# A small GpSimd scratch write after each block's gathers in the neighbour-sum and message-sum phases

A Trainium2 kernel in raw Bass, reviewed for correctness before it was run.

## The reference

~~~python
import numpy as np
import jax
import jax.numpy as jnp
def _softmax(x, axis=-1):
    return jax.nn.softmax(x, axis=axis)
def _gelu(x):
    return jax.nn.gelu(x, approximate=True)
def _silu(x):
    return jax.nn.silu(x)
def _sigmoid(x):
    return jax.nn.sigmoid(x)
def _layernorm(x, axis=-1, eps=1e-05):
    m = jnp.mean(x, axis=axis, keepdims=True)
    v = jnp.var(x, axis=axis, keepdims=True)
    return (x - m) / jnp.sqrt(v + eps)
def _scatter_add(tgt, idx, src, axis=0):
    return tgt.at[idx].add(src)
def _segment_sum(src, seg, n):
    return jax.ops.segment_sum(src, seg, n)
kernel_name = 'mk_gnn_ffn_d2_gnn_r32_20dd61'
def setup_inputs(seed: int=0):
    np.random.seed(seed)
    _w = jnp.asarray
    def _rec_inputs():
        import jax
        import jax.numpy as jnp
        _gk = jax.random.key(seed)
        x = -0.0002117 + 1 * jax.random.normal(jax.random.fold_in(_gk, 1), (3125, 256), jnp.float32)
        _s = jax.random.randint(jax.random.fold_in(_gk, 2), (25000,), 0, 3125, jnp.int32)
        _d = jax.random.randint(jax.random.fold_in(_gk, 3), (25000,), 0, 3125, jnp.int32)
        _loop = jnp.arange(3125, dtype=jnp.int32)
        src = jnp.concatenate([_s, _d, _loop])
        dst = jnp.concatenate([_d, _s, _loop])
        _o = jnp.argsort(dst, stable=True)
        src = src[_o]
        dst = dst[_o]
        edge_attr_4 = 0.00117183 + 1.0004 * jax.random.normal(jax.random.fold_in(_gk, 12), (53125, 4), jnp.float32)
        edge_attr_8 = -0.000615933 + 0.999959 * jax.random.normal(jax.random.fold_in(_gk, 13), (53125, 8), jnp.float32)
        node_vec1 = jax.random.uniform(jax.random.fold_in(_gk, 14), (3125, 1), jnp.float32, 0.0, 1)
        return (x, src, dst, edge_attr_4, edge_attr_8, node_vec1)
    x, src, dst, edge_attr_4, edge_attr_8, node_vec1 = _rec_inputs()
    def _L0_gnn_setup():
        import jax, jax.numpy as jnp
        import numpy as np
        N = 3125
        E = 50000
        D = 256
        BN_EPS = 1e-05
        key = jax.random.key(seed)
        ks = jax.random.split(key, 6)
        node_feats = jax.random.normal(ks[0], (N, D), dtype=jnp.float32)
        src = jax.random.randint(ks[1], (E,), 0, N, dtype=jnp.int64)
        dst = jax.random.randint(ks[2], (E,), 0, N, dtype=jnp.int64)
        eps = jnp.zeros((1,), dtype=jnp.float32)
        W1 = jax.random.normal(ks[3], (D, 2 * D), dtype=jnp.float32) * (1.0 / np.sqrt(D))
        b1 = jnp.zeros((2 * D,), dtype=jnp.float32)
        W2 = jax.random.normal(ks[4], (2 * D, D), dtype=jnp.float32) * (1.0 / np.sqrt(2 * D))
        b2 = jnp.zeros((D,), dtype=jnp.float32)
        gamma = jnp.ones((D,), dtype=jnp.float32)
        beta = jnp.zeros((D,), dtype=jnp.float32)
        return {'node_feats': node_feats, 'src': src, 'dst': dst, 'eps': eps, 'W1': W1, 'b1': b1, 'W2': W2, 'b2': b2, 'gamma': gamma, 'beta': beta}
    _L0_gnn_all = _L0_gnn_setup()
    _L0_gnn_in = {k: v for k, v in _L0_gnn_all.items() if k in ('eps', 'W1', 'b1', 'W2', 'b2', 'gamma', 'beta')}
    del _L0_gnn_all
    def _L0_ffn_setup():
        import jax, jax.numpy as jnp
        import numpy as np
        B, S, H, F, E, K = (8, 128, 256, 512, 16, 2)
        EPS = 1e-05
        key = jax.random.key(seed)
        ks = jax.random.split(key, 9)
        sc = 0.02
        return {'x': jax.random.normal(ks[0], (B, S, H), dtype=jnp.float32), 'gate_w': jax.random.normal(ks[1], (H, E), dtype=jnp.float32) * sc, 'gate_b': jnp.zeros((E,), dtype=jnp.float32), 'w1': jax.random.normal(ks[2], (E, H, F), dtype=jnp.float32) * sc, 'b1': jnp.zeros((E, F), dtype=jnp.float32), 'w2': jax.random.normal(ks[3], (E, F, H), dtype=jnp.float32) * sc, 'b2': jnp.zeros((E, H), dtype=jnp.float32), 'gamma': jnp.ones((H,), dtype=jnp.float32), 'beta': jnp.zeros((H,), dtype=jnp.float32)}
    _L0_ffn_all = _L0_ffn_setup()
    _L0_ffn_in = {k: v for k, v in _L0_ffn_all.items() if k in ('gate_w', 'gate_b', 'w1', 'b1', 'w2', 'b2', 'gamma', 'beta')}
    del _L0_ffn_all
    def _L1_gnn_setup():
        import jax, jax.numpy as jnp
        import numpy as np
        import math
        N = 30000
        E = 18750
        MUL = 64
        NES = 8
        FCN = 64
        NUM_NEIGHBORS = 20.0
        SILU_NORM = 1.679
        INV_SQRT3 = 1.0 / math.sqrt(3.0)
        def _split(x):
            return (x[:, :MUL], x[:, MUL:].reshape(-1, MUL, 3))
        key = jax.random.key(seed)
        ks = jax.random.split(key, 16)
        inp = {'node_input': jax.random.normal(ks[0], (N, 4 * MUL), jnp.float32), 'node_attr': jnp.ones((N, 1), jnp.float32), 'edge_src': jax.random.randint(ks[1], (E,), 0, N), 'edge_dst': jax.random.randint(ks[2], (E,), 0, N), 'edge_attr': jax.random.normal(ks[3], (E, 4), jnp.float32), 'edge_scalars': jax.random.normal(ks[4], (E, NES), jnp.float32), 'sc_w0': jax.random.normal(ks[5], (MUL, MUL), jnp.float32), 'sc_w1': jax.random.normal(ks[6], (MUL, MUL), jnp.float32), 'lin1_w0': jax.random.normal(ks[7], (MUL, MUL), jnp.float32), 'lin1_w1': jax.random.normal(ks[8], (MUL, MUL), jnp.float32), 'fc_w1': jax.random.normal(ks[9], (NES, FCN), jnp.float32), 'fc_w2': jax.random.normal(ks[10], (FCN, 4 * MUL), jnp.float32), 'lin2_w00': jax.random.normal(ks[11], (MUL, MUL), jnp.float32), 'lin2_w01': jax.random.normal(ks[12], (MUL, MUL), jnp.float32), 'lin2_w10': jax.random.normal(ks[13], (MUL, MUL), jnp.float32), 'lin2_w11': jax.random.normal(ks[14], (MUL, MUL), jnp.float32)}
        return inp
    _L1_gnn_all = _L1_gnn_setup()
    _L1_gnn_in = {k: v for k, v in _L1_gnn_all.items() if k in ('sc_w0', 'sc_w1', 'lin1_w0', 'lin1_w1', 'fc_w1', 'fc_w2', 'lin2_w00', 'lin2_w01', 'lin2_w10', 'lin2_w11')}
    del _L1_gnn_all
    def _L1_ffn_setup():
        import jax, jax.numpy as jnp
        import numpy as np
        C = 256
        HID = 1024
        E = 8
        TEMP = 1.0
        key = jax.random.key(seed)
        ks = jax.random.split(key, 7)
        x = jax.random.normal(ks[0], (8, 512, C), dtype=jnp.float32)
        W1 = jax.random.normal(ks[1], (C, HID), dtype=jnp.float32) * 0.02
        b1 = jnp.zeros((HID,), dtype=jnp.float32)
        Wg = jax.random.normal(ks[2], (HID, E), dtype=jnp.float32) * 0.02
        bg = jnp.zeros((E,), dtype=jnp.float32)
        Wd = jax.random.normal(ks[3], (E, HID, C), dtype=jnp.float32) * 0.02
        bd = jnp.zeros((E, C), dtype=jnp.float32)
        return {'x': x, 'W1': W1, 'b1': b1, 'Wg': Wg, 'bg': bg, 'Wd': Wd, 'bd': bd}
    _L1_ffn_all = _L1_ffn_setup()
    _L1_ffn_in = {k: v for k, v in _L1_ffn_all.items() if k in ('W1', 'b1', 'Wg', 'bg', 'Wd', 'bd')}
    del _L1_ffn_all
    return {'x': x, 'src': src, 'dst': dst, 'edge_attr_4': edge_attr_4, 'edge_attr_8': edge_attr_8, 'node_vec1': node_vec1, 'L0_gnn_eps': _L0_gnn_in['eps'], 'L0_gnn_W1': _L0_gnn_in['W1'], 'L0_gnn_b1': _L0_gnn_in['b1'], 'L0_gnn_W2': _L0_gnn_in['W2'], 'L0_gnn_b2': _L0_gnn_in['b2'], 'L0_gnn_gamma': _L0_gnn_in['gamma'], 'L0_gnn_beta': _L0_gnn_in['beta'], 'L0_ffn_gate_w': _L0_ffn_in['gate_w'], 'L0_ffn_gate_b': _L0_ffn_in['gate_b'], 'L0_ffn_w1': _L0_ffn_in['w1'], 'L0_ffn_b1': _L0_ffn_in['b1'], 'L0_ffn_w2': _L0_ffn_in['w2'], 'L0_ffn_b2': _L0_ffn_in['b2'], 'L0_ffn_gamma': _L0_ffn_in['gamma'], 'L0_ffn_beta': _L0_ffn_in['beta'], 'L1_gnn_sc_w0': _L1_gnn_in['sc_w0'], 'L1_gnn_sc_w1': _L1_gnn_in['sc_w1'], 'L1_gnn_lin1_w0': _L1_gnn_in['lin1_w0'], 'L1_gnn_lin1_w1': _L1_gnn_in['lin1_w1'], 'L1_gnn_fc_w1': _L1_gnn_in['fc_w1'], 'L1_gnn_fc_w2': _L1_gnn_in['fc_w2'], 'L1_gnn_lin2_w00': _L1_gnn_in['lin2_w00'], 'L1_gnn_lin2_w01': _L1_gnn_in['lin2_w01'], 'L1_gnn_lin2_w10': _L1_gnn_in['lin2_w10'], 'L1_gnn_lin2_w11': _L1_gnn_in['lin2_w11'], 'L1_ffn_W1': _L1_ffn_in['W1'], 'L1_ffn_b1': _L1_ffn_in['b1'], 'L1_ffn_Wg': _L1_ffn_in['Wg'], 'L1_ffn_bg': _L1_ffn_in['bg'], 'L1_ffn_Wd': _L1_ffn_in['Wd'], 'L1_ffn_bd': _L1_ffn_in['bd']}
def reference(x, src, dst, edge_attr_4, edge_attr_8, node_vec1, L0_gnn_eps, L0_gnn_W1, L0_gnn_b1, L0_gnn_W2, L0_gnn_b2, L0_gnn_gamma, L0_gnn_beta, L0_ffn_gate_w, L0_ffn_gate_b, L0_ffn_w1, L0_ffn_b1, L0_ffn_w2, L0_ffn_b2, L0_ffn_gamma, L0_ffn_beta, L1_gnn_sc_w0, L1_gnn_sc_w1, L1_gnn_lin1_w0, L1_gnn_lin1_w1, L1_gnn_fc_w1, L1_gnn_fc_w2, L1_gnn_lin2_w00, L1_gnn_lin2_w01, L1_gnn_lin2_w10, L1_gnn_lin2_w11, L1_ffn_W1, L1_ffn_b1, L1_ffn_Wg, L1_ffn_bg, L1_ffn_Wd, L1_ffn_bd):
    import jax
    import jax.numpy as jnp
    def _L0_gnn_ref(node_feats, src, dst, eps, W1, b1, W2, b2, gamma, beta):
        import jax, jax.numpy as jnp
        import numpy as np
        N = 3125
        E = 50000
        D = 256
        BN_EPS = 1e-05
        n = node_feats.shape[0]
        neigh = jax.ops.segment_sum(node_feats[src], dst, num_segments=n)
        h = (1.0 + eps) * node_feats + neigh
        h = jax.nn.relu(h @ W1 + b1) @ W2 + b2
        mean = jnp.mean(h, axis=0)
        var = jnp.mean(jnp.square(h - mean), axis=0)
        h = (h - mean) * jax.lax.rsqrt(var + BN_EPS) * gamma + beta
        return h
    def _L0_ffn_ref(x, gate_w, gate_b, w1, b1, w2, b2, gamma, beta):
        import jax, jax.numpy as jnp
        import numpy as np
        B, S, H, F, E, K = (8, 128, 256, 512, 16, 2)
        EPS = 1e-05
        gate_logits = x @ gate_w + gate_b
        topk_vals, topk_idx = jax.lax.top_k(gate_logits, K)
        topk_w = jax.nn.softmax(topk_vals, axis=-1)
        h = jax.nn.relu(jnp.einsum('bsh,ehf->bsef', x, w1) + b1)
        expert_out = jnp.einsum('bsef,efh->bseh', h, w2) + b2
        sel = jnp.take_along_axis(expert_out, topk_idx[:, :, :, None], axis=2)
        moe = jnp.sum(topk_w[..., None] * sel, axis=2)
        y = x + moe
        mu = jnp.mean(y, axis=-1, keepdims=True)
        var = jnp.var(y, axis=-1, keepdims=True)
        return (y - mu) / jnp.sqrt(var + EPS) * gamma + beta
    def _L1_gnn_ref(node_input, node_attr, edge_src, edge_dst, edge_attr, edge_scalars, sc_w0, sc_w1, lin1_w0, lin1_w1, fc_w1, fc_w2, lin2_w00, lin2_w01, lin2_w10, lin2_w11):
        import jax, jax.numpy as jnp
        import numpy as np
        import math
        N = 30000
        E = 18750
        MUL = 64
        NES = 8
        FCN = 64
        NUM_NEIGHBORS = 20.0
        SILU_NORM = 1.679
        INV_SQRT3 = 1.0 / math.sqrt(3.0)
        def _split(x):
            return (x[:, :MUL], x[:, MUL:].reshape(-1, MUL, 3))
        n = node_input.shape[0]
        inv_mul = 1.0 / math.sqrt(MUL)
        x0, x1 = _split(node_input)
        a = node_attr
        s0 = x0 @ sc_w0 * a * inv_mul
        s1 = jnp.einsum('nuc,uv->nvc', x1, sc_w1) * a[:, :, None] * inv_mul
        y0 = x0 @ lin1_w0 * a * inv_mul
        y1 = jnp.einsum('nuc,uv->nvc', x1, lin1_w1) * a[:, :, None] * inv_mul
        h = jax.nn.silu(edge_scalars @ fc_w1 * (1.0 / math.sqrt(NES))) * SILU_NORM
        w = h @ fc_w2 * (1.0 / math.sqrt(FCN))
        w_a, w_b, w_c, w_d = (w[:, :MUL], w[:, MUL:2 * MUL], w[:, 2 * MUL:3 * MUL], w[:, 3 * MUL:])
        xg0 = y0[edge_src]
        xg1 = y1[edge_src]
        ea0 = edge_attr[:, :1]
        ea1 = edge_attr[:, 1:4]
        mid0 = w_a * xg0 * ea0
        mid1 = w_b * jnp.einsum('euc,ec->eu', xg1, ea1) * INV_SQRT3
        mid2 = (w_c * xg0)[:, :, None] * ea1[:, None, :]
        mid3 = (w_d * ea0)[:, :, None] * xg1
        mids = jnp.concatenate([mid0, mid1, mid2.reshape(-1, 3 * MUL), mid3.reshape(-1, 3 * MUL)], axis=1)
        agg = jax.ops.segment_sum(mids, edge_dst, num_segments=n)
        agg = agg * (1.0 / math.sqrt(NUM_NEIGHBORS))
        z0a = agg[:, :MUL]
        z0b = agg[:, MUL:2 * MUL]
        z1a = agg[:, 2 * MUL:5 * MUL].reshape(n, MUL, 3)
        z1b = agg[:, 5 * MUL:].reshape(n, MUL, 3)
        inv2 = 1.0 / math.sqrt(2 * MUL)
        o0 = (z0a @ lin2_w00 + z0b @ lin2_w01) * a * inv2
        o1 = (jnp.einsum('nuc,uv->nvc', z1a, lin2_w10) + jnp.einsum('nuc,uv->nvc', z1b, lin2_w11)) * a[:, :, None] * inv2
        c_s = math.sin(math.pi / 8.0)
        c_x = math.cos(math.pi / 8.0)
        out0 = c_s * s0 + c_x * o0
        out1 = c_s * s1 + c_x * o1
        return jnp.concatenate([out0, out1.reshape(n, 3 * MUL)], axis=1)
    def _L1_ffn_ref(x, W1, b1, Wg, bg, Wd, bd):
        import jax, jax.numpy as jnp
        import numpy as np
        C = 256
        HID = 1024
        E = 8
        TEMP = 1.0
        orig_shape = x.shape
        xf = x.reshape(-1, orig_shape[-1])
        H = jax.nn.gelu(xf @ W1 + b1, approximate=False)
        probs = jax.nn.softmax((H @ Wg + bg) / TEMP, axis=-1)
        assign = jnp.argmax(probs, axis=-1)
        out = jnp.zeros_like(xf)
        for e in range(Wd.shape[0]):
            y = H @ Wd[e] + bd[e]
            sel = (assign == e)[:, None]
            out = out + jnp.where(sel, probs[:, e:e + 1] * y, 0.0)
        return out.reshape(orig_shape)
    x = x + _L0_gnn_ref(_layernorm(x, axis=-1), src, dst, L0_gnn_eps, L0_gnn_W1, L0_gnn_b1, L0_gnn_W2, L0_gnn_b2, L0_gnn_gamma, L0_gnn_beta)
    x = x + _L0_ffn_ref(_layernorm(x, axis=-1)[None], L0_ffn_gate_w, L0_ffn_gate_b, L0_ffn_w1, L0_ffn_b1, L0_ffn_w2, L0_ffn_b2, L0_ffn_gamma, L0_ffn_beta)[0]
    x = x + _L1_gnn_ref(_layernorm(x, axis=-1), node_vec1, src, dst, edge_attr_4, edge_attr_8, L1_gnn_sc_w0, L1_gnn_sc_w1, L1_gnn_lin1_w0, L1_gnn_lin1_w1, L1_gnn_fc_w1, L1_gnn_fc_w2, L1_gnn_lin2_w00, L1_gnn_lin2_w01, L1_gnn_lin2_w10, L1_gnn_lin2_w11)
    x = x + _L1_ffn_ref(_layernorm(x, axis=-1)[None], L1_ffn_W1, L1_ffn_b1, L1_ffn_Wg, L1_ffn_bg, L1_ffn_Wd, L1_ffn_bd)[0]
    return x
_drawn_inputs = setup_inputs
def setup_inputs(seed=0):
    import zlib
    import numpy as np
    out = dict(_drawn_inputs(seed))
    spreads = {'L0_gnn_b1': (0.0, 0.526),
     'L0_gnn_b2': (0.0, 0.8),
     'L0_gnn_gamma': (1.0, 0.2),
     'L0_gnn_beta': (0.0, 0.1),
     'L0_ffn_gate_b': (0.0, 0.275),
     'L0_ffn_b1': (0.0, 0.8),
     'L0_ffn_b2': (0.0, 0.1),
     'L0_ffn_gamma': (1.0, 0.2),
     'L0_ffn_beta': (0.0, 0.1),
     'L1_ffn_b1': (0.0, 0.8),
     'L1_ffn_bg': (0.0, 0.8),
     'L1_ffn_bd': (0.0, 0.8)}
    factors = {'L1_ffn_W1': 6.468, 'L1_ffn_Wg': 6.558, 'L1_ffn_Wd': 7.798}
    for name, (base, spread) in spreads.items():
        noise = np.random.default_rng([zlib.crc32(name.encode()), seed]).standard_normal(out[name].shape)
        drawn = base * np.exp(spread * noise) if base else spread * noise
        out[name] = jnp.asarray(drawn.astype(out[name].dtype))
    for name, factor in factors.items():
        out[name] = (out[name] * factor).astype(out[name].dtype)
    return out
~~~

## The kernel before

This version passed the check below.

Parts that the change does not touch are left out, as marked.

~~~python
from contextlib import ExitStack
import math
import concourse.bass as bass
from concourse import mybir
N, D = 3125, 256
E = 53125
P = 125
T = N // P
G = 5
NG = T // G
W = G * P
CUTS = [(0, 313), (313, W)]
SPANS = [(0, 112), (112, P)]
EC = E // P
ER = 25
EG = EC // ER
REC = 16
TAIL = 256
KC = 2
SB = KC * 128
NB = -(-E // SB)
NPAIR = NB + T - 1
HALVES = [(0, 128), (128, NB - 128)]
LANES = 256
WREC = D + 4
TOK = 128
EPS = 1e-5
MAGIC = 12582912.0
VALS = 128 * 6 + 800
OFF = 128 * 6
MUL = 64
INV_MUL = 1.0 / math.sqrt(MUL)
SILU_NORM = 1.679
C_S, C_X = math.sin(math.pi / 8.0), math.cos(math.pi / 8.0)
F32, BF16, I32, U32 = mybir.dt.float32, mybir.dt.bfloat16, mybir.dt.int32, mybir.dt.uint32
ALU, ACT, AX = mybir.AluOpType, mybir.ActivationFunctionType, mybir.AxisListType
ds = bass.ds
GNN_B1, GNN_B2, GNN_GAMMA, GNN_BETA, FFN0_B1, FFN1_B1 = 0, 4, 6, 8, 10, 74
VEC_ROWS = 82
GIN_HID = 512
class Kept:
    pass
HR = 6
class Phase:
# ... lines 45 to 57 left out
    def sb(self, name, shape, dt=F32):
        return self.ctx.enter_context(self.nc.sbuf_tensor(f"{self.name}_{name}", shape, dt))
    def ps(self, name, shape, dt=F32):
        return self.ctx.enter_context(self.nc.psum_tensor(f"{self.name}_ps_{name}", shape, dt))
    def sem(self, name):
        self.taken.append(self.nc.alloc_semaphore(f"{self.name}_{name}"))
# ... lines 64 to 97 left out
def prepare(nc, k):
    BG = T * EG
    CW = 17
# ... lines 101 to 417 left out
                chain(dve.tensor_scalar(out, x, 1.0 / size, (off + 0.5) / size - 0.5, ALU.mult, ALU.add))
                chain(dve.tensor_scalar(out, out, MAGIC, None, ALU.add))
                chain(dve.tensor_scalar(out, out, MAGIC, None, ALU.subtract))
            start = tile_start
            chain(dve.memset(start[:, 0:1], 0.0))
            chain(dve.memset(start[:, T:T + 1], float(E)))
            chain(dve.memset(dshift[:, :], 0.0))
            dve.wait_ge(counted, 1)
            chain(dve.tensor_reduce(start[:, 1:T], ps_count[:, :, :], AX.X, ALU.add))
            whole(at_b[:, :], start[:, :], SB, 0.0)
            whole(before_b[:, :], start[:, :], SB, -1.0)
            chain(dve.tensor_tensor(some[:, :], start[:, 1:T + 1], start[:, 0:T], ALU.is_gt))
            chain(dve.tensor_tensor(pairs_n[:, :], before_b[:, 1:T + 1], at_b[:, 0:T], ALU.subtract))
            chain(dve.scalar_tensor_tensor(pairs_n[:, :], pairs_n[:, :], 1.0, some[:, :], ALU.add, ALU.mult))
            chain(dve.tensor_copy(pair_end[:, 0, :], pairs_n[:, :]))
            side, gap = 0, 1
            while gap < T:
                chain(dve.tensor_copy(pair_end[:, 1 - side, 0:gap], pair_end[:, side, 0:gap]))
                chain(dve.tensor_tensor(pair_end[:, 1 - side, gap:T], pair_end[:, side, gap:T], pair_end[:, side, 0:T - gap], ALU.add))
                side, gap = 1 - side, 2 * gap
            end = pair_end[:, side, :]
            chain(dve.tensor_tensor(shift[:, :], pairs_n[:, :], end, ALU.subtract))
            chain(dve.tensor_tensor(shift[:, :], shift[:, :], at_b[:, 0:T], ALU.add))
            chain(dve.tensor_tensor(dshift[:, 0:T - 1], shift[:, 1:T], shift[:, 0:T - 1], ALU.subtract))
            lanes = lane[:, :].unsqueeze(2).to_broadcast([128, 2, T])
            chain(dve.tensor_tensor(cmp[:, :, :], lanes, end.unsqueeze(1).to_broadcast([128, 2, T]), ALU.is_ge))
            chain(dve.tensor_reduce(col[:, 0, :], cmp[:, :, :], AX.X, ALU.add))
            chain(dve.tensor_tensor(cmp[:, :, :], cmp[:, :, :], dshift[:, :].unsqueeze(1).to_broadcast([128, 2, T]), ALU.mult))
            chain(dve.tensor_reduce(col[:, 1, :], cmp[:, :, :], AX.X, ALU.add))
            chain(dve.tensor_tensor(col[:, 1, :], col[:, 1, :], lane[:, :], ALU.add))
            for q in range(2):
                for c in range(2):
                    dve.tensor_copy(wide[:, q, c, :], col[:, q, c:c + 1].to_broadcast([128, 128])).then_inc(wide_made, 1)
            statistics(0)
            statistics(1)
            scales(0)
            dve.wait_ge(rows_ready, 1)
            chain(dve.tensor_copy(block_row[:, :], ps_wide[:, 256:512]))
            for h in range(2):
                dve.tensor_scalar(chosen[:, h, :], block_row[:, 0:NPAIR], lane[:, h:h + 1], None, ALU.is_equal).then_inc(chosen_made, 1)
            statistics(2)
            scales(1)
            statistics(3)
            scales(2)
            statistics(4)
            scales(3)
            dve.wait_ge(chosen_made, 2)
            chain(dve.tensor_copy(tile_row[:, :], ps_wide[:, 0:256]))
            chain(dve.tensor_scalar(k.pair_tile[0:1, :], tile_row[0:1, 0:NPAIR], float(T - 1), None, ALU.min))
            chain(dve.tensor_scalar(block_row[0:1, 0:NPAIR], block_row[0:1, 0:NPAIR], float(NB - 1), None, ALU.min))
            chain(dve.tensor_scalar(k.pair_need[0:1, :], block_row[0:1, 0:NPAIR], 1.0, None, ALU.add))
            scales(4)
            dve.wait_ge(blocks_ready, 1)
            dve.tensor_copy(k.block_src[:, :, :].rearrange("p n u -> p u n"), ps_block[:, :, 0:NB])
            dve.wait_ge(field_ready, 1)
            dve.scalar_tensor_tensor(k.pair_dst[:, :, :].rearrange("p n u -> p u n"),
                                     tile_row[:, 0:NPAIR].unsqueeze(1).to_broadcast([128, KC, NPAIR]), float(-P),
                                     ps_two[1][:, :, :], ALU.mult, ALU.add)
            dve.wait_ge(loaded, 16 * vec_loads)
            dve.tensor_scalar(k.eps[:, :], k.eps[:, :], 1.0, None, ALU.add).then_inc(cols_made, 1)
            dve.wait_ge(cols_ready, 1)
            dve.tensor_copy(k.cols[:, :], ps_tot[:, 0:VEC_ROWS]).then_inc(cols_made, 1)
def sum_neighbours(nc, k, m):
    RING, OB, ZB, WB, RB = 32, 4, 3, 2, 6
    LAG = 4
    AHEAD = RING - T
    assert LAG < AHEAD
    QB = 4
    NW = NB // QB
    assert NW * QB == NB and NPAIR >= NB
    with Phase(nc, "sum") as ph:
        got = m.w2[:, :, :, :].rearrange("p e c d -> p (e c d)").rearrange("p (r u d) -> p r u d", r=RING, u=KC)
        onehot = [ph.sb(f"onehot{b}", [128, KC, P]) for b in range(OB)]
        fc1, fc2_raw, fc2 = ph.sb("fc1", [128, QB, 128]), ph.sb("fc2_raw", [128, 4, MUL]), ph.sb("fc2", [128, KC, 4, MUL])
        rec = [ph.sb(f"rec{b}", [128, QB, KC, REC]) for b in range(RB)]
        attr_t = [ph.sb(f"attr_t{b}", [128, 128]) for b in range(2)]
        hid = [ph.sb(f"hid{b}", [128, QB, 128]) for b in range(2)]
        wide = [ph.sb(f"wide{b}", [128, QB, KC, WREC]) for b in range(2)]
        ps_sum = [ph.ps(f"sum{b}", [128, D]) for b in range(ZB)]
        ps_lanes = ph.ps("lanes", [128, P])
        lanes_made = ph.sem("lanes_made")
        ps_e = ph.ps("e", [128, QB, 128])
        ps_w = [ph.ps(f"w{b}", [128, KC, D]) for b in range(WB)]
        ps_t = ph.ps("t", [128, 128])
        got_in, blocks_in = ph.sems("got_in", RING), ph.sem("blocks_in")
        summed, added, masked = ph.sem("summed"), ph.sem("added"), ph.sem("masked")
        fc1_zero, fc_in, fc2_made = ph.sem("fc1_zero"), ph.sem("fc_in"), ph.sem("fc2_made")
        rec_in, stored = ph.sems("rec_in", RB), ph.sems("stored", 2)
        turned, kept, hid_sum, hid_made, w_sum, w_kept = (
            ph.sem(x) for x in ("turned", "kept", "hid_sum", "hid_made", "w_sum", "w_kept"))
        ph.taken.append(k.recs_stored)
        node_in = ph.sem("node_in")
        block = ph.ctx.enter_context(nc.Block())
        @block.sync
        def _(sp):
            def load(g):
                sp.dma_start(rec[g % RB][:, :, :, :].rearrange("p b u w -> p b (u w)"),
                             k.recs[g * QB * SB:(g + 1) * QB * SB, :].rearrange("(b p u) w -> p b (u w)", b=QB, u=KC))\
                  .then_inc(rec_in[g % RB], 16)
            for u in range(2):
                sp.dma_start(fc2_raw[64 * u:64 * u + 64, :, :].rearrange("p k v -> p (k v)"), k.L1_gnn_fc_w2).then_inc(fc_in, 16)
            sp.wait_ge(k.recs_stored, 48)
            for g in range(RB):
                load(g)
            sp.wait_ge(fc1_zero, 1)
            for b in range(QB):
                for u in range(KC):
                    at = 32 * b + REC * u
                    sp.dma_start(fc1[at:at + 8, b, 64 * u:64 * u + 64], k.L1_gnn_fc_w1).then_inc(fc_in, 16)
            for g in range(NW):
                sp.wait_ge(w_kept, QB * (g + 1))
                sp.dma_start(k.edge_w[g * QB * SB:(g + 1) * QB * SB, :].rearrange("(b p u) w -> p b (u w)", b=QB, u=KC),
                             wide[g % 2][:, :, :, :].rearrange("p b u w -> p b (u w)")).then_inc(stored[g % 2], 16)
                if g + RB < NW:
                    load(g + RB)
            with nc.allow_non_contiguous_dma(reason="3125 single words, once"):
                for a, b in SPANS:
                    sp.dma_start(k.node_a[a:b, :], k.node_vec1.rearrange("(t p) o -> p (t o)", p=P)[a:b, :]).then_inc(node_in, 16)
            sp.wait_ge(node_in, 32)
            sp.dma_start(k.gin_w1[:, :, :], k.L0_gnn_W1.rearrange("(c p) h -> p c h", p=128)).then_inc(k.gin_w_in, 16)
            sp.dma_start(k.gin_w2[:, :, :], k.L0_gnn_W2.rearrange("(c p) h -> p c h", p=128)).then_inc(k.gin_w_in, 16)
            sp.dma_start(k.gate_w[:, :, :], k.L0_ffn_gate_w.rearrange("(c p) e -> p c e", p=128)).then_inc(k.gin_w_in, 16)
            for b in range(2):
                sp.wait_ge(stored[b], 16 * (NW // 2))
        @block.gpsimd
        def _(pool):
            def arrived(b):
                pool.wait_ge(got_in[b % RING], (b // RING + 1) * 16 * KC)
                pool.sem_inc(blocks_in, 1)
            for b in range(NB):
                if b > AHEAD:
                    pool.wait_ge(summed, b - AHEAD)
                for u in range(KC):
                    pool.indirect_dma_start(
                        got[:, (b + 1) % RING, u, :], None, k.xn_dram,
                        bass.IndirectOffsetOnAxis(ap=k.block_src[:, b, u:u + 1].bitcast(U32), axis=0)).then_inc(got_in[b % RING], 16)
                if b >= LAG:
                    arrived(b - LAG)
            for b in range(NB - LAG, NB):
                arrived(b)
        @block.tensor
        def _(pe):
            def turn(g):
                pe.wait_ge(rec_in[g % RB], 16 * (g // RB + 1))
                if g >= 1:
                    pe.wait_ge(kept, g)
                pe.transpose(ps_t[:, :], rec[g % RB][:, :, :, :].rearrange("p b u w -> p (b u w)"), k.ident[:, :])\
                  .then_inc(turned, 1)
            def first_layer(g):
                pe.wait_ge(kept, g + 1)
                if g >= 1:
                    pe.wait_ge(hid_made, g)
                for b in range(QB):
                    last = pe.matmul(ps_e[:, b, :], fc1[:, b, :], attr_t[g % 2][:, :],
                                     start=True, stop=True)
                last.then_inc(hid_sum, 1)
            def second_layer(g, b):
                q = g * QB + b
                pe.wait_ge(hid_made, g + 1)
                if q >= WB:
                    pe.wait_ge(w_kept, q - WB + 1)
                pe.matmul(ps_w[q % WB][:, :, :].rearrange("p u d -> p (u d)"), hid[g % 2][:, b, :],
                          fc2[:, :, :, :].rearrange("p u k v -> p (u k v)"), start=True, stop=True).then_inc(w_sum, 1)
            pe.matmul(ps_lanes[:, :], k.onesf[0:1, :], k.iota[0:1, 0:P], start=True, stop=True).then_inc(lanes_made, 1)
            pe.wait_ge(fc_in, 16 * 10)
            pe.wait_ge(fc2_made, 8)
            turn(0)
            turn(1)
            first_layer(0)
            for n in range(NPAIR):
                need = pe.value_load(k.pair_need[0:1, n:n + 1], min_val=1, max_val=NB)
                pe.wait_ge(blocks_in, need)
                pe.wait_ge(masked, n + 1)
                for u in range(KC):
                    last = pe.matmul(ps_sum[n % ZB][0:P, :], onehot[n % OB][:, u, :],
                                     got[:, ds(need % RING, 1), u, :].rearrange("p o d -> p (o d)"),
                                     start=(u == 0), stop=(u == KC - 1))
                last.then_inc(summed, 1)
                g, b = n // QB, n % QB
                if g < NW:
                    if b == 0 and g + 2 < NW:
                        turn(g + 2)
                    if b == 2 and g + 1 < NW:
                        first_layer(g + 1)
                    second_layer(g, b)
        @block.scalar
        def _(act):
            def keep(g):
                act.wait_ge(turned, g + 1)
                act.activation(attr_t[g % 2][:, :], ps_t[:, :], ACT.Copy).then_inc(kept, 1)
            def silu(g):
                act.wait_ge(hid_sum, g + 1)
                act.activation(hid[g % 2][:, :, :], ps_e[:, :, :], ACT.Silu, scale=1.0 / math.sqrt(8)).then_inc(hid_made, 1)
            def keep_weights(g, b):
                q = g * QB + b
                to, r = wide[g % 2], rec[g % RB]
                if b == 0:
                    if g >= 2:
                        act.wait_ge(stored[g % 2], 16 * (g // 2))
                    act.activation(to[:, :, :, D:WREC], r[:, :, :, 9:13], ACT.Copy)
                act.wait_ge(w_sum, q + 1)
                for u in range(KC):
                    act.activation(to[:, b, u, 0:128], ps_w[q % WB][:, u, 0:128], ACT.Copy, scale=r[:, b, u, 8:9])
                act.activation(to[:, b, :, 128:D], ps_w[q % WB][:, :, 128:D], ACT.Copy).then_inc(w_kept, 1)
            act.wait_ge(fc_in, 16 * 10)
            act.wait_ge(fc1_zero, 2)
            for at, (which, factor) in enumerate([(0, 1.0), (3, 1.0), (1, 1.0 / math.sqrt(3.0)), (2, 1.0)]):
                for u in range(KC):
                    act.activation(fc2[64 * u:64 * u + 64, u, at, :], fc2_raw[64 * u:64 * u + 64, which, :], ACT.Copy,
                                   scale=SILU_NORM / 8.0 * factor).then_inc(fc2_made, 1)
            keep(0)
            keep(1)
            silu(0)
            for g in range(NW):
                for b in range(QB):
                    keep_weights(g, b)
                    if b == 0 and g + 2 < NW:
                        keep(g + 2)
                    if b == 2 and g + 1 < NW:
                        silu(g + 1)
        @block.vector
        def _(dve):
# ... lines 640 to 656 left out
def gin_and_route(nc, k, m):
    HC = GIN_HID // 128
    GROUPS = [range(i * G, i * G + G) for i in range(NG)]
    with Phase(nc, "gin") as ph:
# ... lines 661 to 672 left out
        logit, score = ph.sb("logit", [128, T, m.n]), ph.sb("score", [128, T, m.n])
        first, rest, down = ph.sb("first", [128, T, m.n]), ph.sb("rest", [128, T, m.n]), ph.sb("down", [128, m.n])
        best, place = ph.sb("best", [128, 2, T]), ph.sb("place", [128, T])
        diff, ratio, den = ph.sb("diff", [128, T]), ph.sb("ratio", [128, T]), ph.sb("den", [128, T])
# ... lines 677 to 681 left out
        BB, XB = len(back), len(ps_x)
# ... lines 683 to 702 left out
        def _(dve):
# ... lines 704 to 772 left out
            chain(dve.tensor_copy(picks[:, 0, :, :], first[0:P, :, :]))
            chain(dve.scalar_tensor_tensor(rest[0:P, :, :], first[0:P, :, :], -3.0e38, logit[0:P, :, :], ALU.mult, ALU.add))
            best_of(dve, chain, rest[0:P, :, :], best[0:P, 1, :], score[0:P, :, :], place[0:P, :], picks[:, 1, :, :], m.n, down[0:P, :])
            dve.tensor_tensor(diff[0:P, :], best[0:P, 1, :], best[0:P, 0, :], ALU.subtract).then_inc(diff_made, 1)
            dve.wait_ge(ratio_made, 1)
# ... lines 778 to 907 left out
class Experts:
    def __init__(self, nc, ctx, name, n, picks, hid, last=False):
# ... lines 910 to 913 left out
        def sb(what, shape, dt=F32):
            return ctx.enter_context(nc.sbuf_tensor(f"{name}_{what}", shape, dt))
# ... lines 916 to 920 left out
        self.bias_in = nc.alloc_semaphore(f"{name}_bias_in")
        self.wide = hid + D + 1 if last else D + 2
        self.rows = nc.dram_tensor(f"{name}_rows", [N, self.wide], F32, kind="Internal").ap()
        if not last:
            self.pick1 = sb("pick1", [128, self.blocks])
            self.raw_in = nc.alloc_semaphore(f"{name}_raw_in")
            self.results = nc.dram_tensor(f"{name}_results", [picks * N + self.blocks * TOK, D], F32, kind="Internal").ap()
    def hold_weights(self, nc, ctx):
        self.bias = ctx.enter_context(nc.sbuf_tensor(f"{self.name}_bias", [128, self.n, D], F32))
    def hold_table(self, nc, ctx):
        self.table_raw = ctx.enter_context(nc.sbuf_tensor(f"{self.name}_table_raw", [128, 2, 2, 128], F32))
def pick_slots(nc, k, m, bias_dram):
# ... lines 933 to 938 left out
    BY_ACT = 20 if m.picks == 2 else 12
    HEAD, STEP = 8, 5
# ... lines 941 to 1114 left out
def run_experts(nc, k, m, w1_dram, bias_row, function, beta=None):
    HC = m.hid // 128
    S, R, LEAD = 4, 8, 6
    with Phase(nc, f"{m.name}_run") as ph:
# ... lines 1119 to 1123 left out
        HB = HC // 4
# ... lines 1125 to 1284 left out
def combine_table(nc, k, m):
    TB, XB, YB = 3, 4, 3
# ... lines 1287 to 1417 left out
                    act.activation(to[:, MUL:D].rearrange("p (c u) -> p c u", c=3), vectors_apart(x), ACT.Identity, bias=shift, scale=rstd)\
                       .then_inc(xs_made, 1)
            def keep(t):
                act.wait_ge(turned, t + 1)
                if t >= XB:
                    act.wait_ge(made, t - XB + 1)
                act.activation(x_t[t % XB][:, :, :], ps_t[t % TB][:, :, 0:P], ACT.Copy).then_inc(kept, 1)
            def scale(t):
                i, j = t // G, t % G
                act.wait_ge(made, t + 1)
                if j == 0 and i >= 2:
                    act.wait_ge(stored[i % 2], 32 * (i // 2))
                    act.wait_ge(added, 2 * (i - 1))
                act.activation(ys[i % 2][0:P, j, :, :], ps_ys[t % YB][0:P, :, :], ACT.Copy, scale=k.node_a[0:P, t:t + 1]).then_inc(y_made, 1)
            z_sqrt(0)
            x_sqrt(0)
            z_sqrt(1)
            for i in range(NG):
                normalise(i)
                for j in range(G):
                    keep(i * G + j)
                    if j >= 1:
                        scale(i * G + j - 1)
                    if j == 3 and i + 1 < NG:
                        x_sqrt(i + 1)
                scale(i * G + G - 1)
                if i + 2 < NG:
                    z_sqrt(i + 2)
        @block.tensor
        def _(pe):
            def turn(t):
                pe.wait_ge(xs_made, 2 * t + 2)
                if t >= TB:
                    pe.wait_ge(kept, t - TB + 1)
                for q in range(2):
                    last = pe.transpose(ps_t[t % TB][:, q, 0:P], xs[t // G % 2][0:P, t % G, q * 128:(q + 1) * 128], k.ident[0:P, 0:P])
                last.then_inc(turned, 1)
            def products(t):
                pe.wait_ge(kept, t + 1)
                if t >= YB:
                    pe.wait_ge(y_made, t - YB + 1)
                for q in range(2):
                    last = pe.matmul(ps_ys[t % YB][0:P, :, q * 128:(q + 1) * 128], x_t[t % XB][:, q, :], w[:, q, :, :], start=True, stop=True)
                last.then_inc(made, 1)
            turn(0)
            turn(1)
            pe.wait_ge(w_made, 2)
            for t in range(T):
                if t + 2 < T and (t + 2) % G >= 2:
                    turn(t + 2)
                products(t)
                if t + 1 < T and (t + 1) % G == 0:
                    turn(t + 1)
                    turn(t + 2)
def sum_messages(nc, k):
    RING, LAG = 32, 3
    assert NB % 2 == 0
    AHEAD = RING - T
    assert LAG + 2 < AHEAD
    RS, MB, ZB, XB = 4, 4, 6, 3
    LAST = NPAIR // 2 - 3
    assert LAST % RS == LAST % MB == 1 and LAST % XB == 2
    CH = 2 * KC
    NST = NPAIR // 2
    assert NST * 2 == NPAIR
    with Phase(nc, "msg") as ph:
        FACTOR = C_X / math.sqrt(20.0) / math.sqrt(2 * MUL)
        raw, raw_zero, raw_in = k.up_w, ph.sem("raw_zero"), ph.sem("raw_in")
        got = ph.sb("got", [128, RING, KC, 4, MUL])
        lent, used = k.x_sb[:, G:T, :].rearrange("p t d -> p (t d)"), [0]
        def borrow(n):
            used[0] += n
            return lent[:, used[0] - n:used[0]]
        w = [borrow(CH * WREC).rearrange("p (c d) -> p c d", c=CH) if b == 1 else ph.sb(f"w{b}", [128, CH, WREC])
             for b in range(RS)]
        plain = [borrow(CH * P).rearrange("p (c w) -> p c w", c=CH) if b == 1 else ph.sb(f"plain{b}", [128, CH, P])
                 for b in range(MB)]
        scaled = [borrow(3 * CH * P).rearrange("p (x c w) -> p x c w", x=3, c=CH) if b == 1 else ph.sb(f"scaled{b}", [128, 3, CH, P])
                  for b in range(MB)]
        prod = [borrow(CH * 8 * MUL).rearrange("p (c k v) -> p c k v", c=CH, k=8) if b == 2 else ph.sb(f"prod{b}", [128, CH, 8, MUL])
                for b in range(XB)]
        ph.taken.append(k.x_put)
        ps_z = [ph.ps(f"z{b}", [128, 8, MUL]) for b in range(ZB)]
        ps_lanes, lanes_made, rest_zero = ph.ps("lanes", [128, P]), ph.sem("lanes_made"), ph.sem("rest_zero")
        w_in, got_in, blocks_in = ph.sems("w_in", RS), ph.sems("got_in", RING), ph.sem("blocks_in")
        masked, scaled_made, made, summed, added = (
            ph.sem(x) for x in ("masked", "scaled_made", "made", "summed", "added"))
        block = ph.ctx.enter_context(nc.Block())
        @block.sync
        def _(sp):
            for s in range(NST):
                if s >= RS:
                    sp.wait_ge(made, s - RS + 1)
                    sp.wait_ge(scaled_made, s - RS + 1)
                if s == 1:
                    sp.wait_ge(k.x_put, 32 * (NG - 1))
                for h in range(2):
                    n = 2 * s + h
                    need = sp.value_load(k.pair_need[0:1, n:n + 1], min_val=1, max_val=NB)
                    sp.dma_start(w[s % RS][:, KC * h:KC * h + KC, :].rearrange("p u w -> p (u w)"),
                                 k.edge_w[ds((need - 1) * SB, SB), :].rearrange("(p u) w -> p (u w)", u=KC)).then_inc(w_in[s % RS], 16)
            sp.wait_ge(raw_zero, 1)
            w00, w01, w10, w11 = k.L1_gnn_lin2_w00, k.L1_gnn_lin2_w01, k.L1_gnn_lin2_w10, k.L1_gnn_lin2_w11
            for q, (wa, wb) in enumerate([(w00, w11), (w11, w11), (w01, w10), (w10, w10)]):
                sp.dma_start(raw[0:MUL, q, 0:MUL], wa).then_inc(raw_in, 16)
                sp.dma_start(raw[MUL:128, q, MUL:128], wb).then_inc(raw_in, 16)
            sp.wait_ge(summed, LAST + 1)
            for i in range(1, NG):
                for a, b in SPANS:
                    sp.dma_start(k.x_sb[a:b, i * G:i * G + G, :], k.x_dram[i * W:i * W + W, :].rearrange("(j p) d -> p j d", p=P)[a:b, :, :])\
                      .then_inc(k.x_back[i], 16)
        @block.gpsimd
        def _(pool):
            def arrived(first, second):
                for b in (first, second):
                    pool.wait_ge(got_in[b % RING], (b // RING + 1) * 16 * KC)
                pool.sem_inc(blocks_in, 2)
            for b in range(NB):
                if b > AHEAD:
                    pool.wait_ge(made, (b - AHEAD + 1) // 2)
                for u in range(KC):
                    pool.indirect_dma_start(
                        got[:, (b + 1) % RING, u, :, :].rearrange("p k v -> p (k v)"), None, k.y_dram,
                        bass.IndirectOffsetOnAxis(ap=k.block_src[:, b, u:u + 1].bitcast(U32), axis=0)).then_inc(got_in[b % RING], 16)
                if b % 2 == 1 and b >= 3:
                    arrived(b - 3, b - 2)
            arrived(NB - 2, NB - 1)
        @block.scalar
        def _(act):
            rest = k.agg[:, T // 2:T, :].rearrange("p t d -> p (t d)")
            act.activation(rest, k.ident[:, 0:1].to_broadcast([128, (T - T // 2) * 2 * D]), ACT.Copy, scale=0.0).then_inc(rest_zero, 1)
            for s in range(NST):
                act.wait_ge(masked, s + 1)
                act.wait_ge(w_in[s % RS], 32 * (s // RS + 1))
                if s >= MB:
                    act.wait_ge(summed, s - MB + 1)
                for c in range(CH):
                    for x in range(3):
                        last = act.activation(scaled[s % MB][:, x, c, :], plain[s % MB][:, c, :], ACT.Copy,
                                              scale=w[s % RS][:, c, D + x:D + x + 1])
                last.then_inc(scaled_made, 1)
        @block.tensor
        def _(pe):
            pe.matmul(ps_lanes[:, :], k.onesf[0:1, :], k.iota[0:1, 0:P], start=True, stop=True).then_inc(lanes_made, 1)
            for s in range(NST):
                pe.wait_ge(scaled_made, s + 1)
                pe.wait_ge(made, s + 1)
                if s >= ZB // 2:
                    pe.wait_ge(added, 1 + 2 * (s - ZB // 2 + 1))
                mask, by, p = plain[s % MB], scaled[s % MB], prod[s % XB]
                for h in range(2):
                    z = ps_z[(2 * s + h) % ZB]
                    for u in range(KC):
                        c = KC * h + u
                        pe.matmul(z[0:P, 0:4, :], mask[:, c, :], p[:, c, 0:4, :], start=(u == 0), stop=False, skip_group_check=True)
                    for x in range(3):
                        for u in range(KC):
                            c = KC * h + u
                            last = pe.matmul(z[0:P, 4:6 + x:1 + x, :], by[:, x, c, :], p[:, c, 4 + x:8:3 - x, :],
                                             start=False, stop=(x == 2 and u == KC - 1), skip_group_check=True)
                last.then_inc(summed, 1)
        @block.vector
        def _(dve):
            def mask(s):
                if s == 1:
                    dve.wait_ge(k.x_put, 32 * (NG - 1))
                if s >= MB:
                    dve.wait_ge(summed, s - MB + 1)
                dve.tensor_tensor(plain[s % MB][:, :, :], ps_lanes[:, :].unsqueeze(1).to_broadcast([128, CH, P]),
                                  k.pair_dst[:, 2 * s:2 * s + 2, :].rearrange("p n u -> p (n u)").unsqueeze(2)
                                  .to_broadcast([128, CH, P]), ALU.is_equal).then_inc(masked, 1)
            def place(n):
                return dve.value_load(k.pair_need[0:1, n:n + 1], min_val=1, max_val=NB)
            def products(s, need):
                p = prod[s % XB]
                v = w[s % RS][:, :, 0:D].rearrange("p c (k v) -> p c k v", v=MUL)
                dve.wait_ge(w_in[s % RS], 32 * (s // RS + 1))
                dve.wait_ge(blocks_in, need[1])
                if s >= XB:
                    dve.wait_ge(summed, s - XB + 1)
                for h in range(2):
                    y = got[:, ds(need[h] % RING, 1), :, :, :].rearrange("p o u k v -> p (o u) k v")
                    at = slice(KC * h, KC * h + KC)
                    dve.tensor_tensor(p[:, at, 0:8:7, :], v[:, at, 0:4:3, :], y[:, :, 0:1, :].to_broadcast([128, KC, 2, MUL]), ALU.mult)
                    for q in (1, 2):
                        last = dve.tensor_tensor(p[:, at, 3 * q - 2:3 * q + 1, :], v[:, at, q:q + 1, :].to_broadcast([128, KC, 3, MUL]),
                                                 y[:, :, 1:4, :], ALU.mult)
                last.then_inc(made, 1)
            def add_sum(n, tile):
                if n % 2 == 0:
                    dve.wait_ge(summed, n // 2 + 1)
                dve.wait_ge(added, 1 + n)
                if n == 0:
                    dve.wait_ge(rest_zero, 1)
                dve.tensor_tensor(row(k.agg, tile), ps_z[n % ZB][0:P, :, :].rearrange("p k v -> p (k v)"), row(k.agg, tile), ALU.add)\
                   .then_inc(added, 1)
            dve.memset(raw[:, :, :], 0.0).then_inc(raw_zero, 1)
            dve.wait_ge(lanes_made, 1)
            dve.memset(k.agg[:, 0:T // 2, :], 0.0).then_inc(added, 1)
            mask(0)
            need = [place(0), place(1)]
            for s in range(NST + 3):
                if s + 1 < NST:
                    mask(s + 1)
                if s < NST:
                    products(s, need)
                if s >= 3:
                    first, second = 2 * s - 6, 2 * s - 5
                    tile = [dve.value_load(k.pair_tile[0:1, n:n + 1], min_val=0, max_val=T - 1) for n in (first, second)]
                if s + 1 < NST:
# ... lines 1628 to 1637 left out
def update_and_route(nc, k, m):
    UB = 3
    HC = m.hid // 128
    H2, HB = 2 * HC, 2
    GROUPS = [range(i * G, i * G + G) for i in range(NG)]
    with Phase(nc, "route1") as ph:
        QS, QW = 4, 32
# ... lines 1645 to 1917 left out
def run_second_experts(nc, k, m):
    HC = m.hid // 128
    S, R, LEAD = 4, 6, 4
    X, PROB = m.hid, m.hid + D
# ... lines 1922 to 2000 left out
_NAMES = ['x', 'src', 'dst', 'edge_attr_4', 'edge_attr_8', 'node_vec1', 'L0_gnn_eps', 'L0_gnn_W1', 'L0_gnn_b1',
# ... lines 2002 to 2006 left out
def build(nc, inputs, out, stop=99):
# ... lines 2008 to 2015 left out
    with ExitStack() as ctx:
        def sb(name, shape, dt=F32):
            return ctx.enter_context(nc.sbuf_tensor(name, shape, dt))
# ... lines 2019 to 2038 left out
        def dram(name, shape, dt=F32):
            return nc.dram_tensor(name, shape, dt, kind="Internal").ap()
# ... lines 2041 to 2043 left out
        k.recs_stored = nc.alloc_semaphore("recs_stored")
        k.gin_w_in = nc.alloc_semaphore("gin_w_in")
# ... lines 2046 to 2049 left out
        k.x_put = nc.alloc_semaphore("x_put")
        with ExitStack() as held:
            k.xn_sb = held.enter_context(nc.sbuf_tensor("xn0", [128, T, D], F32))
# ... lines 2053 to 2055 left out
            m.w2_in = nc.alloc_semaphore("ffn0_w2_in")
            with nc.sbuf_tensor("ffn0_w2", [128, m.n, m.hid // 128, D], F32) as m.w2:
                with nc.sbuf_tensor("agg0", [128, T, D], F32) as k.agg, nc.sbuf_tensor("gin_w1", [128, 2, GIN_HID], F32) as k.gin_w1, \
                        nc.sbuf_tensor("gin_w2", [128, GIN_HID // 128, D], F32) as k.gin_w2, nc.sbuf_tensor("gate_w", [128, 2, 16], F32) as k.gate_w:
# ... lines 2060 to 2070 left out
        with ExitStack() as held:
            k.agg = held.enter_context(nc.sbuf_tensor("agg1", [128, T, 2 * D], F32))
            k.up_w = held.enter_context(nc.sbuf_tensor("up_w", [128, 4, 128], F32))
            k.x_back = [nc.alloc_semaphore(f"x_back{i}") for i in range(NG)]
            sum_messages(nc, k)
            m = Experts(nc, held, "ffn1", 8, 1, 1024, last=True)
            k.wd = held.enter_context(nc.sbuf_tensor("wd", [128, m.n, m.hid // 128, D], F32))
            k.wd_in = nc.alloc_semaphore("wd_in")
            k.row_stored = [nc.alloc_semaphore(f"row_stored{r}") for r in range(HR)]
# ... lines 2080 to 2083 left out
def kernel(**inputs):
# ... lines 2085 to 2090 left out
    for name in _NAMES:
        a = _np.ascontiguousarray(inputs[name])
        arrays[f"in_{name}"] = a
        aps.append(nc.dram_tensor(f"in_{name}", a.shape, _mybir.dt.from_np(a.dtype), kind="ExternalInput").ap())
    out = nc.dram_tensor("out_0", (N, D), F32, kind="ExternalOutput").ap()
# ... lines 2096 to 2099 left out
~~~

## The change

Both edge-sum phases have GpSimd issue two indirect gathers per 256-edge block, 208 blocks in a row. The change gives each phase a small SBUF scratch tile `rest` and has GpSimd clear it after each block's gathers. This puts a short engine instruction between one block's descriptor work and the next block's. No result is computed from the tile, and the gather order, ring depth and semaphore protocol stay as they were.

~~~diff
--- before.py
+++ after.py
@@ -499,8 +499,9 @@
         ps_e = ph.ps("e", [128, QB, 128])
         ps_w = [ph.ps(f"w{b}", [128, KC, D]) for b in range(WB)]
         ps_t = ph.ps("t", [128, 128])
         got_in, blocks_in = ph.sems("got_in", RING), ph.sem("blocks_in")
+        rest = ph.sb("rest", [128, 32])
         summed, added, masked = ph.sem("summed"), ph.sem("added"), ph.sem("masked")
         fc1_zero, fc_in, fc2_made = ph.sem("fc1_zero"), ph.sem("fc_in"), ph.sem("fc2_made")
         rec_in, stored = ph.sems("rec_in", RB), ph.sems("stored", 2)
         turned, kept, hid_sum, hid_made, w_sum, w_kept = (
@@ -550,8 +551,9 @@
                 for u in range(KC):
                     pool.indirect_dma_start(
                         got[:, (b + 1) % RING, u, :], None, k.xn_dram,
                         bass.IndirectOffsetOnAxis(ap=k.block_src[:, b, u:u + 1].bitcast(U32), axis=0)).then_inc(got_in[b % RING], 16)
+                pool.memset(rest[:, :], 0.0)
                 if b >= LAG:
                     arrived(b - LAG)
             for b in range(NB - LAG, NB):
                 arrived(b)
@@ -1499,8 +1501,9 @@
         ph.taken.append(k.x_put)
         ps_z = [ph.ps(f"z{b}", [128, 8, MUL]) for b in range(ZB)]
         ps_lanes, lanes_made, rest_zero = ph.ps("lanes", [128, P]), ph.sem("lanes_made"), ph.sem("rest_zero")
         w_in, got_in, blocks_in = ph.sems("w_in", RS), ph.sems("got_in", RING), ph.sem("blocks_in")
+        rest = ph.sb("rest", [128, 32])
         masked, scaled_made, made, summed, added = (
             ph.sem(x) for x in ("masked", "scaled_made", "made", "summed", "added"))
         block = ph.ctx.enter_context(nc.Block())
         @block.sync
@@ -1538,8 +1541,9 @@
                 for u in range(KC):
                     pool.indirect_dma_start(
                         got[:, (b + 1) % RING, u, :, :].rearrange("p k v -> p (k v)"), None, k.y_dram,
                         bass.IndirectOffsetOnAxis(ap=k.block_src[:, b, u:u + 1].bitcast(U32), axis=0)).then_inc(got_in[b % RING], 16)
+                pool.memset(rest[:, :], 0.0)
                 if b % 2 == 1 and b >= 3:
                     arrived(b - 3, b - 2)
             arrived(NB - 2, NB - 1)
         @block.scalar
~~~

## The check

The check is the build for the chip, then a run in the instruction-level simulator with its race detector on. The run must end, and the outputs must be finite and agree with the reference within bounds. The ways it can end:

A. it passes
B. a data race: two accesses to the same memory (SBUF, PSUM or DRAM) that nothing orders, a PSUM bank conflict among them
C. a semaphore race: a wait that different increments can meet, or an increment or clear that is not ordered with a wait and can change what the wait sees
D. deadlock or hang: instructions wait on each other for ever, whether the build finds the cycle, the simulator stops, or the run times out
E. NaN or inf turns up in an output or on the way
F. wrong values: finite, but they differ from the reference by more than the check allows
G. a read of memory that was never written or still holds another tile's data, or an access out of bounds
H. the build refuses the kernel: no space, an operand or instruction that the hardware rules do not allow, or a check of the builder such as low-precision accumulation
I. the chip stops the program with an error

## The review, before the run

The change adds one SBUF tile per phase, `rest = ph.sb("rest", [128, 32])`, and one instruction per trip, `pool.memset(rest[:, :], 0.0)`. It adds no semaphore, PSUM tile or DMA.

**Write after write on `rest` (least trusted place).** The 208 memsets of a phase all write the same 128 bytes per partition. None carries `then_inc`, and GpSimd never waits on one of them. The waits between them, `pool.wait_ge(got_in[...])` and `pool.wait_ge(summed, ...)` or `made`, concern DMAs and other engines. Only GpSimd program order therefore orders memset b before memset b+1.

On the chip this is harmless. The Trainium skill's GPSIMD Engine Reference says core k owns partitions 16k to 16k+15 and starts its next share after finishing the last. Its hazard is a read of partitions that a different core wrote. Here each core rewrites its own bytes with the same zeros, and nothing reads them. A detector that demands a semaphore even for a same-engine write after write would report this. The kernel shows no other unsynchronised rewrite to settle the point.

**End of phase.** `rest` is freed with the phase, and a later phase may place a tile there. The last memset is followed by the final `arrived(...)` calls, which wait for gathers and then run `pool.sem_inc`. Ordering the memset itself against the next phase depends on the `Block`/`Phase` exit, whose code is not shown. The phases already reuse freed SBUF across that exit.

**SBUF space, message phase.** This is the tight phase, since it borrows 20 of the 25 tiles of `k.x_sb`.
- `x_sb` takes 25600 bytes, `agg1` 51200, `up_w` 2048 and `got` 65536.
- Three own `w` take 12480, three `plain` 6000, three `scaled` 18000 and two `prod` 16384.
- The sum is 197248 of about 212992 usable bytes.
- `block_src` (1664), `pair_dst` (1856), the two pair rows (up to 1856) and small constants bring it to about 204600.
- Some persistent tensors are not shown, but 128 more bytes very probably fit.

**SBUF space, neighbour phase.** `x_sb`, `xn0` and `agg0` take 76800, `w2` (which also holds `got`) 65536, the GIN and gate weights 8320, and the phase's own tiles about 34000. That is about 185 KB before small persistents, so there is room.

**Names.** In `sum_messages` the scalar body assigns its own `rest = k.agg[:, T // 2:T, :]`. That name is local to the nested function, so the GpSimd body still closes over the new tile, and `agg` is not cleared by GpSimd. The tensor names `sum_rest` and `msg_rest` are distinct, and `rest_zero` is a semaphore.

**Semaphore counts.** These are unchanged. Each `got_in[b % RING]` gets 32 per use, and `arrived` waits for `(b // RING + 1) * 16 * KC`. `blocks_in` still reaches 208: one per block in the first phase, two per pair of blocks in the second. GpSimd remains its only incrementer.

**Ring reuse.** Slot `(b + 1) % RING` is still guarded by `summed >= b - AHEAD` or `made >= (b - AHEAD + 1) // 2`. The memset comes after the gathers and delays `arrived` only slightly.

**Deadlock.** The memset waits on nothing, so it adds no edge to the wait graph. `assert LAG < AHEAD` (4 < 7) and `LAG + 2 < AHEAD` (5 < 7) still hold.

**Operand rules.** An fp32 SBUF memset on 128 partitions is ordinary GpSimd work. PSUM is not touched.

**Port contention.** GpSimd and VectorE share a port pair, so a memset may wait or make VectorE wait. That costs time only.

**Numerics and uninitialised reads.** `rest` is never read and no value in the data path changes.

The suspicion that stays open is how strictly a same-engine rewrite is judged. Ordered, in-place rewrites by the same cores with no reader should be accepted.

A 62%, B 26%, C 1%, D 2%, E 1%, F 1%, G 1%, H 5%, I 1%.

Forecast: A.

## The result

The version failed with a data race.

~~~text
RaceCondition: Single-core race (core 0)
WRITE(sum_rest) without proper synchronization with prior op WRITE(sum_rest) which is Pool instruction #27, but this WRITE is only synchronized with Pool instructions through #24.
Prior Instruction I-1251 :  PL Memset out=[dt.float32@sum_rest_set:[[32, 128], [1, 32]]] mode=Const constant=0 
Current Instruction I-1258 :  PL Memset out=[dt.float32@sum_rest_set:[[32, 128], [1, 32]]] mode=Const constant=0 
~~~

## The repair

A later version passed the same check. Against the failing version:

~~~diff
--- before.py
+++ after.py
@@ -494,19 +494,19 @@
         hid = [ph.sb(f"hid{b}", [128, QB, 128]) for b in range(2)]
         wide = [ph.sb(f"wide{b}", [128, QB, KC, WREC]) for b in range(2)]
         ps_sum = [ph.ps(f"sum{b}", [128, D]) for b in range(ZB)]
         ps_lanes = ph.ps("lanes", [128, P])
         lanes_made = ph.sem("lanes_made")
         ps_e = ph.ps("e", [128, QB, 128])
         ps_w = [ph.ps(f"w{b}", [128, KC, D]) for b in range(WB)]
         ps_t = ph.ps("t", [128, 128])
         got_in, blocks_in = ph.sems("got_in", RING), ph.sem("blocks_in")
-        rest = ph.sb("rest", [128, 32])
+        rest, rested = ph.sb("rest", [128, 32]), ph.sem("rested")
         summed, added, masked = ph.sem("summed"), ph.sem("added"), ph.sem("masked")
         fc1_zero, fc_in, fc2_made = ph.sem("fc1_zero"), ph.sem("fc_in"), ph.sem("fc2_made")
         rec_in, stored = ph.sems("rec_in", RB), ph.sems("stored", 2)
         turned, kept, hid_sum, hid_made, w_sum, w_kept = (
             ph.sem(x) for x in ("turned", "kept", "hid_sum", "hid_made", "w_sum", "w_kept"))
         ph.taken.append(k.recs_stored)
         node_in = ph.sem("node_in")
         block = ph.ctx.enter_context(nc.Block())
         @block.sync
@@ -546,19 +546,21 @@
                 pool.wait_ge(got_in[b % RING], (b // RING + 1) * 16 * KC)
                 pool.sem_inc(blocks_in, 1)
             for b in range(NB):
                 if b > AHEAD:
                     pool.wait_ge(summed, b - AHEAD)
                 for u in range(KC):
                     pool.indirect_dma_start(
                         got[:, (b + 1) % RING, u, :], None, k.xn_dram,
                         bass.IndirectOffsetOnAxis(ap=k.block_src[:, b, u:u + 1].bitcast(U32), axis=0)).then_inc(got_in[b % RING], 16)
-                pool.memset(rest[:, :], 0.0)
+                if b >= 1:
+                    pool.wait_ge(rested, b)
+                pool.memset(rest[:, :], 0.0).then_inc(rested, 1)
                 if b >= LAG:
                     arrived(b - LAG)
             for b in range(NB - LAG, NB):
                 arrived(b)
         @block.tensor
         def _(pe):
             def turn(g):
                 pe.wait_ge(rec_in[g % RB], 16 * (g // RB + 1))
                 if g >= 1:
@@ -1496,19 +1498,19 @@
                  for b in range(MB)]
         scaled = [borrow(3 * CH * P).rearrange("p (x c w) -> p x c w", x=3, c=CH) if b == 1 else ph.sb(f"scaled{b}", [128, 3, CH, P])
                   for b in range(MB)]
         prod = [borrow(CH * 8 * MUL).rearrange("p (c k v) -> p c k v", c=CH, k=8) if b == 2 else ph.sb(f"prod{b}", [128, CH, 8, MUL])
                 for b in range(XB)]
         ph.taken.append(k.x_put)
         ps_z = [ph.ps(f"z{b}", [128, 8, MUL]) for b in range(ZB)]
         ps_lanes, lanes_made, rest_zero = ph.ps("lanes", [128, P]), ph.sem("lanes_made"), ph.sem("rest_zero")
         w_in, got_in, blocks_in = ph.sems("w_in", RS), ph.sems("got_in", RING), ph.sem("blocks_in")
-        rest = ph.sb("rest", [128, 32])
+        rest, rested = ph.sb("rest", [128, 32]), ph.sem("rested")
         masked, scaled_made, made, summed, added = (
             ph.sem(x) for x in ("masked", "scaled_made", "made", "summed", "added"))
         block = ph.ctx.enter_context(nc.Block())
         @block.sync
         def _(sp):
             for s in range(NST):
                 if s >= RS:
                     sp.wait_ge(made, s - RS + 1)
                     sp.wait_ge(scaled_made, s - RS + 1)
@@ -1536,19 +1538,21 @@
                     pool.wait_ge(got_in[b % RING], (b // RING + 1) * 16 * KC)
                 pool.sem_inc(blocks_in, 2)
             for b in range(NB):
                 if b > AHEAD:
                     pool.wait_ge(made, (b - AHEAD + 1) // 2)
                 for u in range(KC):
                     pool.indirect_dma_start(
                         got[:, (b + 1) % RING, u, :, :].rearrange("p k v -> p (k v)"), None, k.y_dram,
                         bass.IndirectOffsetOnAxis(ap=k.block_src[:, b, u:u + 1].bitcast(U32), axis=0)).then_inc(got_in[b % RING], 16)
-                pool.memset(rest[:, :], 0.0)
+                if b >= 1:
+                    pool.wait_ge(rested, b)
+                pool.memset(rest[:, :], 0.0).then_inc(rested, 1)
                 if b % 2 == 1 and b >= 3:
                     arrived(b - 3, b - 2)
             arrived(NB - 2, NB - 1)
         @block.scalar
         def _(act):
             rest = k.agg[:, T // 2:T, :].rearrange("p t d -> p (t d)")
             act.activation(rest, k.ident[:, 0:1].to_broadcast([128, (T - T // 2) * 2 * D]), ACT.Copy, scale=0.0).then_inc(rest_zero, 1)
             for s in range(NST):
                 act.wait_ge(masked, s + 1)
~~~

## Which parts matter

Each of these was run through the same check:

- only the part of the repair at lines 503 to 503 (from `rest = ph.sb("rest", [128, 32])`) of the failing version: failed with a data race, as before
- only the part of the repair at lines 1505 to 1505 (from `rest = ph.sb("rest", [128, 32])`) of the failing version: failed with a data race, as before
- the repair without its part at lines 555 to 555 (from `pool.memset(rest[:, :], 0.0)`) of the failing version: failed with a data race, as before
- the repair without its part at lines 1545 to 1545 (from `pool.memset(rest[:, :], 0.0)`) of the failing version: failed with a data race ("RaceCondition: Single-core race (core 0) / WRITE(msg_rest) without proper synchronization with prior op WRITE(msg_rest) which is Pool instruction #780, but this WRITE is only synchronized with Pool instructions through #777. / Prior Instruction I-29835 :  PL Memset out=[dt.float32@msg_rest_set:[[32, 128], [1, 32]]] mode=Const constant=0 ")

## Why

The fault is the new line `pool.memset(rest[:, :], 0.0)`, which stands once in the block loop of `sum_neighbours` and once in that of `sum_messages`. Each loop runs `NB` = 208 trips (53125 edges over 256, rounded up). Every trip writes the whole of the same `[128, 32]` tile, so each memset is a write after write on the one before.

Nothing ties them together. The memset has no `then_inc`, so no semaphore records that it has finished, and no instruction waits for it. The other waits in the Pool stream do not help. In the first loop `pool.wait_ge(summed, b - AHEAD)` starts only at b = 8, since `AHEAD` is 32 - 25 = 7. There the waits inside `arrived` start at b = 4 (`LAG` = 4) and prove only that gathers have landed. Between the first two memsets of the first loop there is no Pool wait at all, only two gather issues.

The tool says this. The current write of `sum_rest` conflicts with a prior write that is Pool instruction #27, while the current one "is only synchronized with Pool instructions through #24". Both instructions are printed as the same full-tile Pool memset. For these Pool memsets the detector did not count program order as synchronization.

The repair allocates a semaphore `rested` in each phase, puts `.then_inc(rested, 1)` on the memset, and adds `pool.wait_ge(rested, b)` before it when b >= 1. Before memset b exactly b memsets have been issued. The count can reach b only when all of them are complete, so the wait has one meaning. It cannot block for good, because those memsets stand earlier in the same stream and none waits on anything later.

The runs of parts separate the pieces:
- Either allocation line alone (line 503 or 1505) leaves the race. It only provides the semaphore.
- Without the part at line 555 the race stays as before, so the first loop needs its own increment and wait.
- Without the part at line 1545 the race moves to `msg_rest`, again a Pool memset against a Pool memset: prior #780, synchronized through #777. So line 555 cures the first loop, and the second has the same fault independently.

The increment and the wait were always changed together. Either one alone is not run, but a wait without an increment would never be met, and an increment without a wait orders nothing.

The repair is a true ordering and not a mere silencing: each memset starts after the previous one is complete. No output depended on that order, because nothing reads the tile and every write stores zero. Taking the tile and the memset out also passes, since that is the version before the change.

The gathers, `got_in`, `blocks_in` and the ring guards have nothing to do with the fault. Nor does the scalar body's local `rest` in `sum_messages`.

Two things stay open. The numbers #24 and #777 are not traced to particular instructions here. The last memset of each phase is never waited for through `rested`, yet the repaired version passed. Whether the `Block` or `Phase` exit covers it cannot be seen, as that code is left out.

## On a chip

Probably no harm on a chip. By the Trainium skill's GPSIMD Engine Reference each Q7 core works on its own 16 partitions and takes the next instruction after finishing its share of the last. By the code every memset writes the same zeros and nothing reads `rest`, so the missing order between the memsets cannot change a value; no chip run is shown.

## The review in hindsight

The review found the right place and the right mechanism, yet chose A. It wrote that "None carries `then_inc`, and GpSimd never waits on one of them". It also said that a detector demanding a semaphore for a same-engine write after write "would report this", and gave B 26%.

The step that went wrong is the close: "Ordered, in-place rewrites by the same cores with no reader should be accepted." That answers whether the chip would be harmed. The check asks whether the detector sees an ordering. The review left open whether program order counts as one and forecast as if it did.

It also said that "The kernel shows no other unsynchronised rewrite to settle the point." Apart from matmuls that accumulate into one PSUM tile, such as the `KC` matmuls into `ps_sum`, the printed lines show no plain one, and that was itself evidence. The shown code guards same-engine accesses with semaphores in several places. In `add_sum`, VectorE waits on `dve.wait_ge(added, 1 + n)`, and every increment of `added` in the lines shown is on a VectorE instruction. In `prepare`, `dve.wait_ge(chosen_made, 2)` stands before the rewrite of `block_row`, and `chosen_made` is incremented by VectorE itself. A passing kernel that waits on its own engine's semaphores before touching its own data again suggests that the detector may want them, and the bare memset has none.

The work on SBUF space, names, semaphore counts and deadlock agrees with the result.

## What to carry to other kernels

When a change adds an instruction to a loop, look at what it writes even if nobody reads it: a scratch tile rewritten on every trip is a write after write. Here the race detector did not take program order between two Pool memsets as ordering, so for a repeated write look for what records its completion and what waits for that before the next one. Here waits on other work in the same stream, such as DMA arrivals, did not stand in for it. If the same line is added in two loops, check each loop: here repairing only the first moved the report to the second.
